# Vision transformer layer: patch embedding, gated attention, routed and anchor expert feed-forward

A Trainium2 kernel in raw Bass, and a series of changes to it. Each change is traced through the code, then its result is given.

The kernel handles 1184 tokens as 11 tiles in three blocks: patch embedding, normalisation, q/k/v and gate projections, masked attention without a softmax, and an output projection. For each block the tensor engine computes routing logits in PSUM, the scalar engine applies the Sigmoid, and the vector engine's `choose` keeps the best groups and experts. The gpsimd engine scatters token rows into per-list rows in DRAM, and 112 list tiles (87 routed, 25 anchor) are then gathered, transposed, multiplied by weights held in `W`, weighted, and added by accumulating DMAs into four DRAM chains `sums_d`. The chains are loaded back, added to `h` and stored. Ordering is by explicit semaphores and each engine's own queue order: counters such as `rt_ps` and `rt_ok` pass PSUM banks between engines, `step` orders dependent vector instructions, and `added` counts landed adds.

## The inputs

The reference program's inputs, by name, type and shape:

~~~text
x: float32 [32, 3, 96, 96]
cls_tok: float32 [1, 1, 256]
L0_tok_W: float32 [256, 768]
L0_tok_b: float32 [256]
L0_tok_pos_embd: float32 [1, 36, 256]
L0_attn_Wq: float32 [256, 256]
L0_attn_Wk: float32 [256, 256]
L0_attn_Wv: float32 [256, 256]
L0_attn_Wo: float32 [256, 256]
L0_attn_Wg1: float32 [256, 16]
L0_attn_Wg2: float32 [16, 256]
L0_attn_ln_w: float32 [256]
L0_attn_ln_b: float32 [256]
L0_ffn_gate_weight: float32 [32, 256]
L0_ffn_gate_bias: float32 [32]
L0_ffn_w_gate: float32 [32, 256, 128]
L0_ffn_w_up: float32 [32, 256, 128]
L0_ffn_w_down: float32 [32, 128, 256]
L0_ffn_shared_w_gate: float32 [256, 128]
L0_ffn_shared_w_up: float32 [256, 128]
L0_ffn_shared_w_down: float32 [128, 256]
L0_ffn_anchor_w_gate: float32 [16, 256, 64]
L0_ffn_anchor_w_up: float32 [16, 256, 64]
L0_ffn_anchor_w_down: float32 [16, 64, 256]
~~~

## The kernel

This version passes the check below. Parts that the changes do not touch are left out, as marked.

~~~python
from contextlib import ExitStack
import numpy as np
import concourse.bass as bass
from concourse import mybir
F32 = mybir.dt.float32
I32 = mybir.dt.int32
U32 = mybir.dt.uint32
ALU = mybir.AluOpType
ACT = mybir.ActivationFunctionType
AX = mybir.AxisListType
P = 128
D = 256
KC = D // P
IMAGES, PATCHES = 32, 36
SEQ = PATCHES + 1
TOKENS = IMAGES * SEQ
PC = 3 * 16 * 16 // P
HEADS, HD = 16, 16
TT = 3 * SEQ
TP = 112
TILES = [TT] * (IMAGES // 3) + [IMAGES % 3 * SEQ]
NT = len(TILES)
BLOCKS = [[0, 1, 2, 3], [4, 5, 6, 7], [8, 9, 10]]
BT = 4 * TT
EPS = 1e-5
EXPERTS, GROUPS, TOPK = 32, 4, 6
GE = EXPERTS // GROUPS
ANCHORS = 16
LISTS = EXPERTS + ANCHORS
CHOICES = TOPK + 1
ROUTED_SCALE, ANCHOR_ALPHA = 0.2, 0.1
HIDDEN, ANCHOR_HIDDEN = P, P // 2
UP_COLS, ANCHOR_UP_COLS = KC * 2 * HIDDEN, KC * 2 * ANCHOR_HIDDEN
WX, ANCHOR_WX = UP_COLS + D, ANCHOR_UP_COLS + D
W_COLS = EXPERTS * WX + ANCHORS * ANCHOR_WX
LIST_ROWS = TOKENS
DUMMY_ROW = LISTS * LIST_ROWS
ROW = D + LISTS + 1
ROUTED_TILES = (TOKENS * TOPK + EXPERTS * (P - 1)) // P
ANCHOR_TILES = (TOKENS + ANCHORS * (P - 1)) // P
XT = ROUTED_TILES + ANCHOR_TILES
CH = 4
FILL_ROW = NT * TP
SUM_ROWS = 11 * P
EARLY_COLS = 23276
PIECES = [(0, 4), (4, 8), (8, 10), (10, NT)]
assert FILL_ROW + P <= SUM_ROWS
TABLE_AFTER = 8
BIG = 3.0e38
assert CH == 4 and XT % CH == 0
def cols(t):
    return (t % 4) * TT
def build(nc, pt, wt, posr, brow, wqkv, wo, wg1, wg2, lnwb, gwt, gbias, sgu, sd, wx,
          ident_c, cmask_c, hmask_c, cs_c, before_c, small_c, out):
    with ExitStack() as ctx:
        def sb(name, shape, dt=F32):
            return ctx.enter_context(nc.sbuf_tensor(name, shape, dt))
        def sem(name):
            return ctx.enter_context(nc.semaphore(name))
        W = sb("W", [P, W_COLS])
        taken = [W_COLS - EARLY_COLS]
        late = [taken[0]]
        def early(shape):
            n = int(np.prod(shape))
            v = W[:, taken[0]:taken[0] + n]
            taken[0] += n
            assert taken[0] <= W_COLS
            if len(shape) == 2:
                return v.rearrange("p (a b) -> p a b", b=shape[1])
            if len(shape) == 3:
                return v.rearrange("p (a b c) -> p a b c", b=shape[1], c=shape[2])
            return v
# ... lines 73 to 118 left out
        mv = sb("mv", [P, 2, 4, 2])
        nwt = sb("nwt", [P, 4, 4])
        nwt_i = nwt[:, :, :].bitcast(I32)
        sig = sb("sig", [P, 4, EXPERTS])
        sc = sb("sc", [P, 4, EXPERTS])
        top8 = sb("top8", [P, 4 * GROUPS, 8])
        gs = sb("gs", [P, 3, 4 * GROUPS])
        cmp = sb("cmp", [P, 2, 4, GROUPS, GROUPS])
        tv = sb("tv", [P, 4, 8])
        ti = sb("ti", [P, 4, 8], U32)
        ai = sb("ai", [P, 4], U32)
        idx = sb("idx", [P, 4, CHOICES])
        chosen = sb("chosen", [P, 4, LISTS])
# ... lines 132 to 144 left out
        def later(n):
            v = e_sb[:, at[0]:at[0] + n]
            at[0] += n
            assert at[0] <= 2 * HEADS * TT
            return v
        G = later(4 * ROW).rearrange("p (u r) -> p u r", u=4)
        GT = later(2 * D).rearrange("p (u k s) -> p u k s", u=2, k=KC)
        S = later(2 * P).rearrange("p (u s) -> p u s", u=2)
        H = later(2 * P).rearrange("p (u s) -> p u s", u=2)
        HT = later(2 * P).rearrange("p (u s) -> p u s", u=2)
        UPW = sb("UPW", [P, 2, UP_COLS])
        Y = later(4 * D).rearrange("p (u s) -> p u s", u=4)
# ... lines 157 to 161 left out
        B = [ctx.enter_context(nc.psum_tensor(f"B{i}", [P, 512], F32)) for i in range(8)]
        rows_d = nc.dram_tensor("rows_d", [DUMMY_ROW + P, ROW], F32).ap()
        sums_d = [nc.dram_tensor(f"sums{c}_d", [SUM_ROWS, D], F32).ap() for c in range(CH)]
# ... lines 165 to 179 left out
        sgu_ps, ssilu_ok, sh_ok, shT_ps, shT_ok, sd_ps, hs_ok = (
            sem("sgu_ps"), sem("ssilu_ok"), sem("sh_ok"), sem("shT_ps"), sem("shT_ok"), sem("sd_ps"), sem("hs_ok"))
        g_ld = [sem(f"g_ld{u}") for u in range(4)]
        T_ps, gt_ok, U_ps, silu_ok, H_ok, upw_ok, D_ps, Y_ok = (
            sem("T_ps"), sem("gt_ok"), sem("U_ps"), sem("silu_ok"), sem("H_ok"), sem("upw_ok"), sem("D_ps"), sem("Y_ok"))
        added = [sem(f"added{c}") for c in range(CH)]
        meta_ok = sem("meta_ok")
        fin_ld = [(sem(f"fin_ld{q}a"), sem(f"fin_ld{q}b")) for q in range(len(PIECES))]
        fin_ok, fin_pair, out_st = sem("fin_ok"), sem("fin_pair"), sem("out_st")
        block = ctx.enter_context(nc.Block())
        def group_wait(eng, s, n):
            if n > 0:
                eng.wait_ge(s, n)
        def is_anchor(i, anchor):
            return i >= ROUTED_TILES if isinstance(i, int) else anchor
        def groups(eng, body):
            def straight(lo, hi):
                for i in range(lo, hi):
                    body(i, i, i >= ROUTED_TILES)
            def loop(lo, hi, anchor):
                with eng.Fori(lo // 4, hi // 4) as j:
                    for u in range(4):
                        body(4 * j + u, u + 4, anchor)
            last_routed = (ROUTED_TILES - 2) // 4 * 4
            first_anchor = -(-(ROUTED_TILES + 2) // 4) * 4
            straight(0, 4)
            loop(4, last_routed, False)
            straight(last_routed, first_anchor)
            loop(first_anchor, XT - 4, True)
            straight(XT - 4, XT)
        def entry(engine, q, i, top):
            return nc.values_load(table[0:1, q, bass.ds(i, 1)], engines=(engine,), min_val=0, max_val=top,
                                  skip_runtime_bounds_check_because="the table is computed within these bounds")
        def load_chunk(eng, c):
            eng.dma_start(w_patch[:, c, :], wt[:, c, :]).then_inc(chunk[c], 16)
            eng.dma_start(patches[:, 0, c, :], pt[:, c, 0:BT]).then_inc(chunk[c], 16)
        EMBED_BANK = [0, 1, 2, 3]
        EMBED_BANK_LATER = [7, 6, 7, 6]
        def up_bank(t):
            return B[(6 if t < 4 else 4) + t % 2]
        @block.sync
        def _(sp):
            def load_patches(b):
                n = sum(TILES[t] for t in BLOCKS[b])
                sp.dma_start(patches[:, b % 2, :, 0:n], pt[:, :, b * BT:b * BT + n]).then_inc(ld[f"patch{b}"], 16)
            for c in range(0, PC, 2):
                load_chunk(sp, c)
# ... lines 227 to 239 left out
            sp.dma_start(rows_d[0:DUMMY_ROW, :].rearrange("(l r) n -> r l n", r=LIST_ROWS)[0:P, :, :],
                         padrow[:, :].unsqueeze(1).to_broadcast([P, LISTS, ROW])).then_inc(empty, 16)
            sp.dma_start(W[:, 0:late[0]], wx[:, 0:late[0]]).then_inc(ld["lists"], 16)
            for c in range(CH):
                sp.dma_start(sums_d[c].rearrange("(a p) n -> p a n", p=P),
                             padrow[:, 0:D].unsqueeze(1).to_broadcast([P, SUM_ROWS // P, D])).then_inc(ini_d, 16)
            sp.dma_start(rows_d[DUMMY_ROW:DUMMY_ROW + P, :], padrow[:, :]).then_inc(ini_d, 16)
            sp.wait_ge(emb_ps, len(BLOCKS[0]))
            load_patches(2)
            def load_late(part):
                lo, hi = late[part], late[part + 1]
                sp.dma_start(W[:, lo:hi], wx[:, lo:hi]).then_inc(ld[f"late{part}"], 16)
            sp.wait_ge(h_emb, NT)
            load_late(0)
# ... lines 254 to 257 left out
            sp.wait_ge(scat, 16 * NT * TOPK)
            sp.wait_ge(ini_d, 16 * (CH + 1))
            sp.wait_ge(table_ok, 1)
            def load_rows(i, u, anchor):
                if isinstance(i, int) and i == ROUTED_TILES:
                    sp.wait_ge(scat_anchor, 16 * NT)
                if not isinstance(i, int) or i >= 4:
                    sp.wait_ge(T_ps, i - 3)
                    sp.wait_ge(meta_ok, i - 3)
                else:
                    sp.wait_ge(en_ok, 4 * NT)
                row = entry(mybir.EngineType.SP, 1, i, DUMMY_ROW)
                sp.dma_start(G[:, u % 4, :], rows_d[bass.ds(row, P), :]).then_inc(g_ld[u % 4], 16)
            groups(sp, load_rows)
            sp.wait_ge(D_ps, XT)
            for q, (lo, hi) in enumerate(PIECES):
                for c in range(CH):
                    if q == 0:
                        sp.wait_ge(added[c], 16 * (XT // CH))
                    sp.dma_start(sums[:, c, lo:hi, :], sums_d[c][lo * TP:hi * TP, :]
                                 .rearrange("(t p) n -> p t n", p=TP)).then_inc(fin_ld[q][c // 2], 16)
            out_v = out.rearrange("(t p) n -> p t n", p=TP)
            for q, (lo, hi) in enumerate(PIECES):
                sp.wait_ge(fin_ok, q + 1)
                sp.dma_start(out_v[:, lo:hi, :], h[0:TP, lo:hi, :]).then_inc(out_st, 16)
            sp.wait_ge(out_st, 16 * len(PIECES))
        @block.gpsimd
        def _(pool):
            pool.memset(ones[:, :], 1.0).then_inc(ini, 1)
            pool.memset(padrow[:, 0:ROW - 1], 0.0)
            pool.iota(padrow_i[:, ROW - 1:ROW], pattern=[[0, 1]], base=FILL_ROW, channel_multiplier=1).then_inc(ini, 1)
            pool.memset(xrow[:, :, D + EXPERTS:D + LISTS], ANCHOR_ALPHA)
            pool.iota(xrow_i[:, :, ROW - 1], pattern=[[TP, NT]], base=0, channel_multiplier=1).then_inc(ini, 1)
            pool.memset(h[:, :, :], 0.0).then_inc(ini, 1)
            pool.wait_ge(ini, 4)
            pool.wait_ge(ld["rest"], 16 * 11)
            def split_heads(t):
                n = TILES[t]
                pool.wait_ge(qkT_ok, t + 1)
                if t >= 2:
                    pool.wait_ge(en_ps, 4 * (t - 1))
                for k in range(KC):
                    pool.tensor_tensor(q_heads[:, t % 2, 8 * k:8 * k + 8, 0:n],
                                       qT[:, t % 2, k, 0:n].unsqueeze(1).to_broadcast([P, 8, n]),
                                       hmask[:, :].unsqueeze(2).to_broadcast([P, 8, n]), ALU.mult).then_inc(qh_ok, 1)
            def scatter(t, choices, done):
                n = TILES[t]
                for j in choices:
                    pool.indirect_dma_start(rows_d, bass.IndirectOffsetOnAxis(ap=slot[0:n, t, j:j + 1], axis=0),
                                            xrow[0:n, t, :], None).then_inc(done, 16)
            for b, tiles in enumerate(BLOCKS):
                for t in tiles:
                    split_heads(t)
                if b == 1:
                    pool.wait_ge(empty, 16)
                if b:
                    for t in BLOCKS[b - 1]:
                        pool.wait_ge(slot_ok, t + 1)
                        scatter(t, range(TOPK), scat)
                        scatter(t, [TOPK], scat_anchor)
            for t in BLOCKS[-1]:
                pool.wait_ge(slot_ok, t + 1)
                scatter(t, range(TOPK), scat)
            for t in BLOCKS[-1]:
                scatter(t, [TOPK], scat_anchor)
            def add_rows(i, u, anchor):
                c = u % CH
                pool.wait_ge(Y_ok, i + 1)
                pool.nop(nofuse=True)
                pool.indirect_dma_start(sums_d[c], bass.IndirectOffsetOnAxis(ap=tok[:, c:c + 1], axis=0),
                                        Y[:, c, :], None, compute_op=ALU.add).then_inc(added[c], 16)
            groups(pool, add_rows)
            for q, (lo, hi) in enumerate(PIECES):
                pool.wait_ge(fin_ld[q][1], 16 * 2)
                pool.tensor_tensor(sums[:, 2, lo:hi, :], sums[:, 2, lo:hi, :], sums[:, 3, lo:hi, :],
                                   ALU.add).then_inc(fin_pair, 1)
        @block.tensor
        def _(pe):
            def out_project(t):
                n = TILES[t]
                pe.wait_ge(ynT_ok, t + 1)
                if t >= 2:
                    pe.wait_ge(h2_ok, t - 1)
                for k in range(KC):
                    m = pe.matmul(B[4 + t % 2][0:n, 0:D], ynT[:, t % 2, k, 0:n], w_o[:, k, :],
                                  start=k == 0, stop=k == KC - 1)
                m.then_inc(wo_ps, 1)
            def route(t):
                n, r = TILES[t], t * TT
                pe.wait_ge(x2T_ok, t + 1)
                if t >= 2:
                    pe.wait_ge(rt_ok, t - 1)
                for k in range(KC):
                    m = pe.matmul(B[t % 2][0:n, 0:EXPERTS], x2T[:, k, r:r + n], w_route[:, k, :],
                                  start=k == 0, stop=k == KC - 1)
                m.then_inc(rt_ps, 1)
            def rank(t):
                n, at = TILES[t], t % 4 * P
                pe.wait_ge(ch_ok, t + 1)
                pe.matmul(B[7][0:n, at:at + LISTS], before[0:n, 0:n], chosen[0:n, t % 4, :], start=True, stop=True)
                pe.matmul(B[7][:, at + LISTS:at + 2 * LISTS], ones[0:n, :], chosen[0:n, t % 4, :],
                          start=True, stop=True).then_inc(rank_ps, 1)
            def embed(t, bank):
                n, b = TILES[t], t // 4
                pe.wait_ge(ld[f"patch{b}"], 16)
                for c in range(PC):
                    m = pe.matmul(B[bank][0:n, 0:D], patches[:, b % 2, c, cols(t):cols(t) + n], w_patch[:, c, :],
                                  start=c == 0, stop=c == PC - 1)
                m.then_inc(emb_ps, 1)
            def transpose2(bank, src, n, done):
                for k in range(KC):
                    m = pe.transpose(bank[:, k * TT:k * TT + n], src[0:n, k * P:(k + 1) * P], ident[0:n, 0:n])
                m.then_inc(done, 1)
            def project(t):
                n = TILES[t]
                for ps, lo, hi, done in ((B[4 + t % 2], 0, 2 * D, qk_ps), (B[6 + t % 2], 2 * D, 3 * D, v_ps)):
                    for k in range(KC):
                        m = pe.matmul(ps[0:n, 0:hi - lo], xnT[:, k, cols(t):cols(t) + n], w_qkv[:, k, lo:hi],
                                      start=k == 0, stop=k == KC - 1)
                    m.then_inc(done, 1)
                if t >= 2:
                    pe.wait_ge(gate_ok, t - 1)
                for k in range(KC):
                    m = pe.matmul(B[t % 2][0:HD, D:D + n], w_g1[:, k, :], xnT[:, k, cols(t):cols(t) + n],
                                  start=k == 0, stop=k == KC - 1)
                m.then_inc(g1_ps, 1)
            def gate(t):
                n = TILES[t]
                pe.wait_ge(g1_ok, t + 1)
                if t >= 2:
                    pe.wait_ge(gate_ok, t - 1)
                pe.matmul(B[t % 2][0:n, 0:D], g1T[:, t % 2, 0:n], w_g2[:, :], start=True, stop=True).then_inc(gate_ps, 1)
            def qk_transpose(t):
                n = TILES[t]
                pe.wait_ge(rope_ok, t + 1)
                if t >= 2:
                    pe.wait_ge(qkT_ok, t - 1)
                for k in range(2 * KC):
                    m = pe.transpose(B[2 + t % 2][:, k * TT:k * TT + n], qk[0:n, t % 4, k * P:(k + 1) * P],
                                     ident[0:n, 0:n])
                m.then_inc(qkT_ps, 1)
            def energies(t):
                n = TILES[t]
                for g in range(4):
                    i = 4 * t + g
                    if g % 2 == 0:
                        pe.wait_ge(qh_ok, 2 * t + g // 2 + 1)
                    if i >= 3:
                        pe.wait_ge(en_ok, i - 2)
                    pe.matmul(B[4 + i % 3][0:n, 0:4 * n], kT[:, t % 2, g // 2, 0:n],
                              q_heads[:, t % 2, 4 * g:4 * g + 4, 0:n],
                              start=True, stop=True).then_inc(en_ps, 1)
            def attend(t):
                n = TILES[t]
                pe.wait_ge(en_ok, 4 * t + 4)
                if t >= 2:
                    pe.wait_ge(og_ok, t - 1)
                for hd in range(HEADS):
                    m = pe.matmul(B[t % 2][0:n, hd * HD:(hd + 1) * HD], energy[0:n, t % 2, hd, 0:n],
                                  v_sb[0:n, t % 4, hd * HD:(hd + 1) * HD], start=True, stop=True)
                m.then_inc(av_ps, 1)
            def s_up(t):
                n, r = TILES[t], t * TT
                if t >= 2:
                    pe.wait_ge(sh_ok, t - 1)
                for k in range(KC):
                    m = pe.matmul(up_bank(t)[0:n, 0:D], x2T[:, k, r:r + n], w_sgu[:, k, :],
                                  start=k == 0, stop=k == KC - 1)
                m.then_inc(sgu_ps, 1)
            def s_transpose(t):
                n = TILES[t]
                pe.wait_ge(sh_ok, t + 1)
                if t >= 2:
                    pe.wait_ge(shT_ok, t - 1)
                pe.transpose(B[2 + t % 2][:, 0:n], H[0:n, t % 2, :], ident[0:n, 0:n]).then_inc(shT_ps, 1)
            def s_down(t):
                n = TILES[t]
                pe.wait_ge(shT_ok, t + 1)
                if t >= 2:
                    pe.wait_ge(hs_ok, t - 1)
                pe.matmul(B[t % 2][0:n, 0:D], HT[:, t % 2, 0:n], w_sd[:, :],
                          start=True, stop=True).then_inc(sd_ps, 1)
            for tiles, c in [(BLOCKS[0][:3], c) for c in range(PC)] + [(BLOCKS[0][3:], c) for c in range(PC)]:
                pe.wait_ge(chunk[c], 32)
# ... lines 442 to 448 left out
            for b, tiles in enumerate(BLOCKS):
                t0, t1 = tiles[0], tiles[-1] + 1
                for t in tiles:
                    pe.wait_ge(xn_ok, t + 1)
                    if t >= 2:
                        pe.wait_ge(xnT_ok, t - 1)
                    transpose2(B[2 + t % 2], xn[:, t % 4, :], TILES[t], xnT_ps)
                if b == 0:
                    pe.wait_ge(ld["rest"], 16 * 11)
                else:
                    pe.wait_ge(rt_ok, t0)
                for t in tiles:
                    pe.wait_ge(xnT_ok, t + 1)
                    if t >= 2:
                        pe.wait_ge(qk_ok, t - 1)
                        pe.wait_ge(v_ok, t - 1)
                        pe.wait_ge(g1_ok, t - 1)
                    project(t)
                    if t > t0:
                        gate(t - 1)
                    if t == t0 + 2:
# ... lines 470 to 487 left out
                if following:
                    if b:
                        pe.wait_ge(slot_ok, t0)
                    embed(t1, EMBED_BANK_LATER[0])
                attend(t1 - 1)
                if following:
                    embed(t1 + 1, EMBED_BANK_LATER[1])
                else:
                    pe.wait_ge(slot_ok, t0)
                    s_up(0)
                    s_up(1)
# ... lines 499 to 528 left out
            def table_rows():
                pe.wait_ge(cols_ok, 1)
                for q in range(3):
                    pe.matmul(B[6][0:1, q * P:(q + 1) * P], tcol[:, q:q + 1], ident[:, :], start=True, stop=True)
                pe.matmul(B[6][:, 3 * P:4 * P], ones[:, :], dups[:, :], start=True, stop=True).then_inc(table_ps, 1)
            pe.wait_ge(h2_ok, NT)
            pe.wait_ge(rt_ok, NT)
            s_transpose(2)
            s_transpose(3)
# ... lines 538 to 559 left out
            def turn_rows(i, u):
                pe.wait_ge(g_ld[u % 4], (i - u % 4) * 4 + 16)
                for k in range(KC):
                    m = pe.transpose(B[u % 2][:, k * P:(k + 1) * P], G[:, u % 4, k * P:(k + 1) * P], ident[:, :])
                m.then_inc(T_ps, 1)
            def up(i, u, anchor):
                pe.wait_ge(gt_ok, i + 1)
                pe.wait_ge(upw_ok, i + 1)
                parts = 1 if anchor else 2
                for m in range(parts):
                    for k in range(KC):
                        at = (k * parts + m) * P
                        mm = pe.matmul(B[2 + u % 2][:, m * P:(m + 1) * P], UPW[:, u % 2, at:at + P], GT[:, u % 2, k, :],
                                       start=k == 0, stop=k == KC - 1)
                mm.then_inc(U_ps, 1)
            def down(i, u, anchor):
                size, at = (ANCHOR_WX, ANCHOR_UP_COLS) if anchor else (WX, UP_COLS)
                e = entry(mybir.EngineType.PE, 0, i, W_COLS - size)
                pe.wait_ge(H_ok, i + 1)
                pe.matmul(B[6 + u % 2][:, 0:D], H[:, u % 2, :], W[:, bass.ds(e, size)][:, at:at + D],
                          start=True, stop=True).then_inc(D_ps, 1)
            def list_tile(i, u, anchor):
                up(i, u, anchor)
                if not isinstance(i, int) or i + 2 < XT:
                    turn_rows(i + 2, u + 2)
                if not isinstance(i, int) or i >= 1:
                    down(i - 1, u - 1, is_anchor(i - 1, anchor))
# ... lines 587 to 591 left out
        def _(act):
            for c in range(1, PC, 2):
                load_chunk(act, c)
            def gate_tanh(t):
                n = TILES[t]
                act.wait_ge(gate_ps, t + 1)
                act.activation(gate_th[0:n, t % 4, :], B[t % 2][0:n, 0:D], ACT.Tanh, scale=0.5).then_inc(gate_ok, 1)
            def copy2(dst, bank, n, s, v, done):
                act.wait_ge(s, v)
                act.copy(dst, bank[:, 0:KC * TT].rearrange("p (k t) -> p k t", k=KC)[:, :, 0:n]).then_inc(done, 1)
            def normal(dst, src, t, done):
                n = TILES[t]
                act.activation(dst, src, ACT.Identity, scale=nwt[0:n, 1, t % 4:t % 4 + 1],
                               bias=nwt[0:n, 3, t % 4:t % 4 + 1]).then_inc(done, 1)
            def s_silu(t):
                n = TILES[t]
                act.wait_ge(sgu_ps, t + 1)
                if t >= 2:
                    act.wait_ge(sh_ok, t - 1)
                act.activation(S[0:n, t % 2, :], up_bank(t)[0:n, 0:P], ACT.Silu).then_inc(ssilu_ok, 1)
            def s_copy(t):
                n = TILES[t]
                act.wait_ge(shT_ps, t + 1)
                if t >= 2:
                    act.wait_ge(sd_ps, t - 1)
                act.copy(HT[:, t % 2, 0:n], B[2 + t % 2][:, 0:n]).then_inc(shT_ok, 1)
            def qk_copy(t):
                n = TILES[t]
                act.wait_ge(qkT_ps, t + 1)
                if t >= 2:
                    act.wait_ge(en_ps, 4 * (t - 1))
                act.copy(qT[:, t % 2, :, 0:n], B[2 + t % 2][:, 0:KC * TT]
                         .rearrange("p (k t) -> p k t", k=KC)[:, :, 0:n])
                act.copy(kT[:, t % 2, :, 0:n], B[2 + t % 2][:, KC * TT:2 * KC * TT]
                         .rearrange("p (k t) -> p k t", k=KC)[:, :, 0:n]).then_inc(qkT_ok, 1)
            for b, tiles in enumerate(BLOCKS):
                t0, t1 = tiles[0], tiles[-1] + 1
                def x_copy(t):
                    copy2(xnT[:, :, cols(t):cols(t) + TILES[t]], B[2 + t % 2], TILES[t], xnT_ps, t + 1, xnT_ok)
                act.wait_ge(ln_ok, 3 * b + 1)
                if b:
                    act.wait_ge(ynT_ps, t0)
                for t in tiles:
                    normal(xn[0:TILES[t], t % 4, :], h[0:TILES[t], t, :], t, xn_ok)
                    if t > t0:
                        x_copy(t - 1)
                x_copy(t1 - 1)
                for t in tiles:
                    n = TILES[t]
                    act.wait_ge(qk_ps, t + 1)
                    act.activation(qk[0:n, t % 4, :], B[4 + t % 2][0:n, :], ACT.Silu).then_inc(qk_ok, 1)
                    act.wait_ge(v_ps, t + 1)
                    act.copy(v_sb[0:n, t % 4, :], B[6 + t % 2][0:n, 0:D]).then_inc(v_ok, 1)
                    act.wait_ge(g1_ps, t + 1)
# ... lines 646 to 655 left out
                def yn_copy(t):
                    n = TILES[t]
                    act.wait_ge(ynT_ps, t + 1)
                    if t >= 2:
                        act.wait_ge(wo_ps, t - 1)
                    for k in range(KC):
                        m = act.activation(ynT[:, t % 2, k, 0:n], B[2 + t % 2][:, k * TT:k * TT + n], ACT.Identity,
                                           scale=ln_wb[:, k, 0:1], bias=ln_wb[:, k, 1:2])
                    m.then_inc(ynT_ok, 1)
# ... lines 665 to 673 left out
                def x2_copy(t):
                    n, r = TILES[t], t * TT
                    copy2(x2T[:, :, r:r + n], B[2 + t % 2], n, x2T_ps, t + 1, x2T_ok)
# ... lines 677 to 681 left out
                act.wait_ge(ln_ok, 3 * b + 3)
                for t in tiles:
                    normal(xrow[0:TILES[t], t, 0:D], h[0:TILES[t], t, :], t, x2_ok)
                    if t > t0:
                        x2_copy(t - 1)
                x2_copy(t1 - 1)
                for t in tiles:
                    n = TILES[t]
                    act.wait_ge(rt_ps, t + 1)
                    if b:
                        act.wait_ge(ch_done, b)
                    act.activation(sig[0:n, t % 4, :], B[t % 2][0:n, 0:EXPERTS], ACT.Sigmoid).then_inc(rt_ok, 1)
            for t in (2, 3):
                s_copy(t)
            for t in (4, 5):
                s_silu(t)
            for t in range(6, NT):
                s_copy(t - 2)
# ... lines 700 to 702 left out
            def list_weights(i, anchor):
                size = ANCHOR_WX if anchor else WX
                return W[:, bass.ds(entry(mybir.EngineType.Activation, 0, i, W_COLS - size), size)]
            def copy_up(weights, u, anchor):
                n = ANCHOR_UP_COLS if anchor else UP_COLS
                act.copy(UPW[:, u % 2, 0:n], weights[:, 0:n]).then_inc(upw_ok, 1)
            def hidden_silu(i, u, anchor):
# ... lines 710 to 715 left out
                if ahead:
                    copy_up(weights, u + 2, is_anchor(i + 2, anchor))
                if not isinstance(i, int) or i >= 1:
                    weigh(i - 1, u - 1)
            def weigh(i, u):
                act.wait_ge(D_ps, i + 1)
                act.wait_ge(meta_ok, i + 1)
                if not isinstance(i, int) or i >= CH:
                    act.wait_ge(added[u % 4], (i - u % 4) * (16 // CH))
                act.copy(tok[:, u % 4:u % 4 + 1], tok_of[:, bass.ds(i, 1)])
                act.activation(Y[:, u % 4, :], B[6 + u % 2][:, 0:D], ACT.Copy, scale=wcol[:, bass.ds(i, 1)]).then_inc(Y_ok, 1)
            act.wait_ge(ld["lists"], 16)
            for part in range(3):
                act.wait_ge(ld[f"late{part}"], 16)
            act.wait_ge(table_ok, 1)
            copy_up(list_weights(0, False), 0, False)
# ... lines 732 to 735 left out
        def _(dve):
            count, norms = [0], [0]
            def step(ins):
                count[0] += 1
                ins.then_inc(dchain, 1)
                dve.wait_ge(dchain, count[0])
            def stat(src, t, w=0):
                n = TILES[t]
                step(dve.bn_stats(stats[0:n, t % 4, :], src))
                step(dve.bn_aggr(mv[0:n, w, t % 4, :], stats[0:n, t % 4, :]))
            def deviations(k, eps, w=0):
# ... lines 747 to 754 left out
                norms[0] += 1
                dve.scalar_tensor_tensor(nwt[:, 3, 0:k], mv[:, w, 0:k, 0], -1.0, y, ALU.mult, ALU.mult).then_inc(ln_ok, 1)
                dve.wait_ge(ln_ok, norms[0])
            def choose(b):
                t0, k, n = BLOCKS[b][0], len(BLOCKS[b]), TT
                t1 = t0 + k
                s, sct = sig[0:n, 0:k, :], sc[0:n, 0:k, :]
                g0, g1, g2 = (gs[0:n, q, 0:GROUPS * k] for q in range(3))
                by_group = sct.rearrange("p k (g e) -> p (k g) e", g=GROUPS)
                pair = [n, k, GROUPS, GROUPS]
                g0_t = g0.rearrange("p (k g) -> p k g", k=k)
                ahead, tie = cmp[0:n, 0, 0:k], cmp[0:n, 1, 0:k]
                dve.wait_ge(rt_ok, t1)
                if t0:
                    dve.wait_ge(rank_ps, t0)
                step(dve.tensor_tensor(sct, s, bias_rt[0:n, :].unsqueeze(1).to_broadcast([n, k, EXPERTS]), ALU.add))
                for g in range(GROUPS * k):
                    m = dve.max(top8[0:n, g, :], by_group[:, g, :])
                step(m)
                step(dve.tensor_tensor(g0, top8[0:n, 0:GROUPS * k, 0], top8[0:n, 0:GROUPS * k, 1], ALU.add))
                others, own = g0_t.unsqueeze(2).to_broadcast(pair), g0_t.unsqueeze(3).to_broadcast(pair)
                dve.tensor_tensor(ahead, others, own, ALU.is_gt)
                step(dve.tensor_tensor(tie, others, own, ALU.is_equal))
                step(dve.tensor_tensor(tie, tie, tri4[0:n, :].rearrange("p (a b) -> p a b", a=GROUPS)
                                       .unsqueeze(1).to_broadcast(pair), ALU.mult))
                step(dve.tensor_tensor(ahead, ahead, tie, ALU.add))
                step(dve.reduce_sum(g1.rearrange("p (k g) -> p k g", k=k), ahead, axis=AX.X))
                step(dve.tensor_scalar(g2, g1, 2.0, -BIG, ALU.is_ge, ALU.mult))
                step(dve.tensor_tensor(by_group, by_group, g2.unsqueeze(2).to_broadcast([n, GROUPS * k, GE]), ALU.add))
                for u in range(k):
                    m = dve.max(tv[0:n, u, :], sc[0:n, u, :])
                step(m)
                for u in range(k):
                    m = dve.max_index(ti[0:n, u, :], tv[0:n, u, :], sc[0:n, u, :])
                step(m)
# ... lines 790 to 796 left out
                for u in range(k):
                    dve.reduce_sum(chosen[0:n, u, :], oh[0:n, u].rearrange("p j e -> p e j"), axis=AX.X).then_inc(ch_ok, 1)
                dve.wait_ge(ch_ok, t1)
                w = xrow[0:n, t0:t1, D:D + EXPERTS]
# ... lines 801 to 805 left out
                dve.tensor_tensor(w, w, wsum[0:n, 1, 0:k].unsqueeze(2).to_broadcast([n, k, EXPERTS]),
                                  ALU.mult).then_inc(ch_done, 1)
                dve.wait_ge(ch_done, b + 1)
            def place(t, t1):
                n, at = TILES[t], t % 4 * P
# ... lines 811 to 818 left out
            def embedded(t, bank):
                n = TILES[t]
                dve.wait_ge(emb_ps, t + 1)
                dve.tensor_tensor(h[0:n, t, :], B[bank][0:n, 0:D], posb[0:n, :], ALU.add).then_inc(h_emb, 1)
                dve.wait_ge(h_emb, t + 1)
            def rope(t):
# ... lines 825 to 829 left out
                half = HD // 2
                def tab(i, lo, hi):
                    return cossin[0:n, i, lo:hi].unsqueeze(1).to_broadcast([n, 2 * HEADS, hi - lo])
                dve.tensor_tensor(a, q, tab(0, 0, HD), ALU.mult)
                dve.tensor_tensor(r_[:, :, 0:half], q[:, :, half:HD], tab(1, 0, half), ALU.mult)
                step(dve.tensor_tensor(r_[:, :, half:HD], q[:, :, 0:half], tab(1, half, HD), ALU.mult))
                dve.tensor_tensor(q, a, r_, ALU.add).then_inc(rope_ok, 1)
                dve.wait_ge(rope_ok, t + 1)
            def mask_energy(t):
# ... lines 839 to 841 left out
                for g in range(4):
                    i = 4 * t + g
                    dve.wait_ge(en_ps, i + 1)
                    dve.tensor_tensor(energy[0:n, t % 2, 4 * g:4 * g + 4, 0:n],
                                      B[4 + i % 3][0:n, 0:4 * n].rearrange("p (h t) -> p h t", h=4),
                                      causal[0:n, 0:n].unsqueeze(1).to_broadcast([n, 4, n]),
                                      ALU.mult).then_inc(en_ok, 1)
            def apply_gate(t):
                n = TILES[t]
                dve.wait_ge(av_ps, t + 1)
                dve.wait_ge(gate_ok, t + 1)
                dve.scalar_tensor_tensor(xn[0:n, t % 4, :], gate_th[0:n, t % 4, :], 1.0,
                                         B[t % 2][0:n, 0:D], ALU.add, ALU.mult).then_inc(og_ok, 1)
                dve.wait_ge(og_ok, t + 1)
                stat(xn[0:n, t % 4, :], t)
            def s_mult(t):
                n = TILES[t]
                dve.wait_ge(ssilu_ok, t + 1)
                if t >= 2:
                    dve.wait_ge(shT_ps, t - 1)
                dve.tensor_tensor(H[0:n, t % 2, :], S[0:n, t % 2, :], up_bank(t)[0:n, P:2 * P],
                                  ALU.mult).then_inc(sh_ok, 1)
            def s_add(t):
                n = TILES[t]
                dve.wait_ge(sd_ps, t + 1)
                dve.tensor_tensor(h[0:n, t, :], B[t % 2][0:n, 0:D], h[0:n, t, :], ALU.add).then_inc(hs_ok, 1)
            step(dve.memset(mv[:, :, :, :], 1.0))
            dve.wait_ge(ld["first"], 16 * 2)
# ... lines 870 to 878 left out
            for b, tiles in enumerate(BLOCKS):
# ... lines 880 to 903 left out
                for t in tiles:
                    n = TILES[t]
                    dve.wait_ge(wo_ps, t + 1)
                    dve.tensor_tensor(h[0:n, t, :], B[4 + t % 2][0:n, 0:D], h[0:n, t, :], ALU.add).then_inc(h2_ok, 1)
                    dve.wait_ge(h2_ok, t + 1)
                    stat(h[0:n, t, :], t)
# ... lines 910 to 922 left out
            def shared(t):
                s_mult(t)
                s_add(t - 2)
# ... lines 926 to 946 left out
            for col, of_list in ((start_c, starts), (over_c, counts), (base_c, base0), (weight_c, iota_l), (list_c, w_start)):
                step(dve.tensor_tensor(t5, mine, of_list, ALU.mult))
                step(dve.reduce_sum(col, t5, axis=AX.X))
            shared(7)
            step(dve.tensor_tensor(dup_c, pcol, start_c, ALU.subtract))
            step(dve.tensor_scalar(dup_c, dup_c, float(P), None, ALU.mult))
            step(dve.tensor_tensor(row_c, dup_c, over_c, ALU.min))
            step(dve.tensor_tensor(dup_c, dup_c, row_c, ALU.subtract))
            step(dve.tensor_tensor(row_c, row_c, base_c, ALU.add))
            step(dve.tensor_scalar(used_c, used_c, -float(DUMMY_ROW), float(DUMMY_ROW), ALU.mult, ALU.add))
            dve.tensor_tensor(row_c, row_c, used_c, ALU.add)
            dve.tensor_scalar(dups[:, :], ident[:, :], dup_c, None, ALU.mult)
            dve.tensor_scalar(weight_c, weight_c, float(D), None, ALU.add).then_inc(cols_ok, 1)
            for t in range(8, NT):
                shared(t)
                if t == TABLE_AFTER + 1:
                    dve.wait_ge(table_ps, 1)
                    dve.tensor_copy(table[:, :, :].rearrange("p a b -> p (a b)"), B[6][0:1, 0:3 * P])
                    dve.tensor_scalar(fresh[:, :], B[6][:, 3 * P:4 * P], pcol, None, ALU.is_le).then_inc(table_ok, 1)
                    dve.wait_ge(table_ok, 1)
            s_add(NT - 2)
            s_add(NT - 1)
            def take_rows(i, v):
                dyn = not isinstance(i, int)
                dve.wait_ge(T_ps, i + 1)
                if dyn or i >= 2:
                    dve.wait_ge(U_ps, i - 1)
                dve.tensor_copy(GT[:, v % 2, :, :].rearrange("p k s -> p (k s)"), B[v % 2][:, 0:D]).then_inc(gt_ok, 1)
                at = entry(mybir.EngineType.DVE, 2, i, ROW - 1)
                dve.tensor_tensor(wcol[:, bass.ds(i, 1)], G[:, v % 4, bass.ds(at, 1)], fresh[:, bass.ds(i, 1)], ALU.mult)
                dve.tensor_copy(tok_of[:, bass.ds(i, 1)], G_i[:, v % 4, ROW - 1:ROW]).then_inc(meta_ok, 1)
            def hidden(i, u, anchor):
                dve.wait_ge(silu_ok, i + 1)
# ... lines 980 to 984 left out
                else:
                    n = HIDDEN
                    ups = B[2 + u % 2][:, P:2 * P]
                dve.tensor_tensor(H[0:n, u % 2, :], S[0:n, u % 2, :], ups, ALU.mult).then_inc(H_ok, 1)
                if not isinstance(i, int) or i + 2 < XT:
                    take_rows(i + 2, u + 2)
            take_rows(0, 0)
            take_rows(1, 1)
            groups(dve, hidden)
            def add_sums(q, c):
                lo, hi = PIECES[q]
                return dve.tensor_tensor(h[0:TP, lo:hi, :], h[0:TP, lo:hi, :], sums[:, c, lo:hi, :], ALU.add)
            for q in range(len(PIECES)):
                dve.wait_ge(fin_ld[q][0], 16 * 2)
                step(add_sums(q, 0))
                step(add_sums(q, 1))
                dve.wait_ge(fin_pair, q + 1)
                add_sums(q, 2).then_inc(fin_ok, 1)
def host_layout(a):
    f = {k: np.asarray(v) for k, v in a.items()}
    def chunks(m):
        return m.reshape(-1, P, m.shape[-1]).transpose(1, 0, 2)
    x = f["x"].reshape(IMAGES, 3, 6, 16, 6, 16).transpose(1, 3, 5, 0, 2, 4).reshape(PC * P, IMAGES, PATCHES)
    patches = np.zeros((PC * P, IMAGES, SEQ), x.dtype)
    patches[:, :, 1:] = x
    pos = np.concatenate([f["cls_tok"][0], f["L0_tok_pos_embd"][0]], 0)
    bias = np.zeros((SEQ, D), pos.dtype)
    bias[1:] = f["L0_tok_b"]
    wq, wk, wv = f["L0_attn_Wq"], f["L0_attn_Wk"], f["L0_attn_Wv"]
    def lists(gate, up, down):
        n, _, hidden = gate.shape
        both = np.stack([m.reshape(n, KC, P, hidden).transpose(2, 0, 1, 3) for m in (gate, up)], 3)
        w = np.zeros((P, n, 2 * KC * hidden + D), gate.dtype)
        w[:, :, 0:2 * KC * hidden] = both.reshape(P, n, 2 * KC * hidden)
        w[0:hidden, :, 2 * KC * hidden:] = down.transpose(1, 0, 2)
        return w.reshape(P, -1)
    wx = np.concatenate([lists(f["L0_ffn_w_gate"], f["L0_ffn_w_up"], f["L0_ffn_w_down"]),
                         lists(f["L0_ffn_anchor_w_gate"], f["L0_ffn_anchor_w_up"], f["L0_ffn_anchor_w_down"])], 1)
    return dict(
        pt=chunks(patches.reshape(PC * P, TOKENS)), wt=chunks(f["L0_tok_W"].T),
        posr=np.tile(pos, (3, 1)), brow=np.tile(bias, (3, 1)),
        wqkv=chunks(np.concatenate([wq, wk, wv], 1)), wo=chunks(f["L0_attn_Wo"]), wg1=chunks(f["L0_attn_Wg1"]),
        wg2=f["L0_attn_Wg2"], lnwb=chunks(np.stack([f["L0_attn_ln_w"], f["L0_attn_ln_b"]], 1)),
        gwt=chunks(f["L0_ffn_gate_weight"].T), gbias=np.tile(f["L0_ffn_gate_bias"], (P, 1)),
        sgu=chunks(np.concatenate([f["L0_ffn_shared_w_gate"], f["L0_ffn_shared_w_up"]], 1)),
        sd=f["L0_ffn_shared_w_down"], wx=wx)
# ... lines 1031 to 1049 left out
def kernel(**inputs):
# ... lines 1051 to 1054 left out
    for name, a in {**host_layout(inputs), **constants()}.items():
        a = np.ascontiguousarray(a)
        arrays[f"in_{name}"] = a
        args[name] = nc.dram_tensor(f"in_{name}", a.shape, mybir.dt.from_np(a.dtype), kind="ExternalInput").ap()
    out = nc.dram_tensor("out_h", (FILL_ROW, D), F32, kind="ExternalOutput").ap()
# ... lines 1060 to 1064 left out
~~~

## The check

Each version is built for the chip and then run in the instruction-level simulator with its race detector on. The run must end, and the outputs must be finite and agree with the reference within bounds. A version can fail by a data race (a PSUM bank conflict among them), a semaphore race, a deadlock, NaN or inf, wrong values, a read of memory that it has not written, or a refusal by the build. The simulator fills memory that was never written with NaN and refuses most reads of bytes that still belong to an earlier tile.

## Change 1, to the kernel above

~~~diff
--- before.py
+++ after.py
@@ -455,8 +455,6 @@
                     transpose2(B[2 + t % 2], xn[:, t % 4, :], TILES[t], xnT_ps)
                 if b == 0:
                     pe.wait_ge(ld["rest"], 16 * 11)
-                else:
-                    pe.wait_ge(rt_ok, t0)
                 for t in tiles:
                     pe.wait_ge(xnT_ok, t + 1)
                     if t >= 2:
~~~

The change drops the `rt_ok` wait that the tensor engine made before the projections of every block after the first. Two things are to be checked: whether the `xn_ok` and `xnT_ok` waits still place the previous block's Sigmoid reads of `B[t % 2]` before `project` and `gate` write those banks, and whether every remaining wait between `route` and those reads still keeps the two engines off one bank.

The removed line made the tensor engine wait until `rt_ok` reached 4, and later 8. On the scalar engine a block's Sigmoids are the last instructions of its loop pass; the next pass issues `normal(xn[...])`, which increments `xn_ok`, and `x_copy`, which increments `xnT_ok`. The Trainium skill's page on PSUM states that ScalarE's queue is strict FIFO and that an increment attached to an engine instruction fires on its completion. `project(4)` writes `B[0]` after `pe.wait_ge(xnT_ok, t + 1)`, a count of 5, and the fifth increment is that of `x_copy(4)`, queued behind the Sigmoids of tiles 0 to 3. `gate(4)` follows `project(5)`. Block 2 has the same chain with a count of 9. The reads therefore precede the writes.

Inside a block, `route(t)` waits for `rt_ok` at t - 1 once t is 2 or more, so Sigmoid t - 2, the last routing reader of `B[t % 2]`, has finished. Sigmoid t waits for `rt_ps` at t + 1, and `route(t + 1)` writes the other bank. The two engines stay off one bank, and a dropped wait closes no circle.

Verdict: it passes the check.

Result: the version passed the check.

## Change 2, on top of change 1

This one passes the check and is taken as given; a later change starts from it.

~~~diff
--- before.py
+++ after.py
@@ -122,7 +122,7 @@
         sig = sb("sig", [P, 4, EXPERTS])
         sc = sb("sc", [P, 4, EXPERTS])
         top8 = sb("top8", [P, 4 * GROUPS, 8])
-        gs = sb("gs", [P, 3, 4 * GROUPS])
+        gs = sb("gs", [P, 4, 4 * GROUPS])
         cmp = sb("cmp", [P, 2, 4, GROUPS, GROUPS])
         tv = sb("tv", [P, 4, 8])
         ti = sb("ti", [P, 4, 8], U32)
@@ -217,6 +217,9 @@
         EMBED_BANK_LATER = [7, 6, 7, 6]
         def up_bank(t):
             return B[(6 if t < 4 else 4) + t % 2]
+        def logits(t):
+            at = t % 4 * EXPERTS
+            return B[0][0:TILES[t], at:at + EXPERTS]
         @block.sync
         def _(sp):
             def load_patches(b):
@@ -345,10 +348,8 @@
             def route(t):
                 n, r = TILES[t], t * TT
                 pe.wait_ge(x2T_ok, t + 1)
-                if t >= 2:
-                    pe.wait_ge(rt_ok, t - 1)
                 for k in range(KC):
-                    m = pe.matmul(B[t % 2][0:n, 0:EXPERTS], x2T[:, k, r:r + n], w_route[:, k, :],
+                    m = pe.matmul(logits(t), x2T[:, k, r:r + n], w_route[:, k, :],
                                   start=k == 0, stop=k == KC - 1)
                 m.then_inc(rt_ps, 1)
             def rank(t):
@@ -377,6 +378,8 @@
                     m.then_inc(done, 1)
                 if t >= 2:
                     pe.wait_ge(gate_ok, t - 1)
+                if t == BLOCKS[t // 4][0] and t:
+                    pe.wait_ge(rt_ok, t)
                 for k in range(KC):
                     m = pe.matmul(B[t % 2][0:HD, D:D + n], w_g1[:, k, :], xnT[:, k, cols(t):cols(t) + n],
                                   start=k == 0, stop=k == KC - 1)
@@ -622,6 +625,12 @@
                          .rearrange("p (k t) -> p k t", k=KC)[:, :, 0:n])
                 act.copy(kT[:, t % 2, :, 0:n], B[2 + t % 2][:, KC * TT:2 * KC * TT]
                          .rearrange("p (k t) -> p k t", k=KC)[:, :, 0:n]).then_inc(qkT_ok, 1)
+            def scores(b):
+                if b:
+                    act.wait_ge(ch_done, b)
+                act.wait_ge(rt_ps, BLOCKS[b][-1] + 1)
+                for t in BLOCKS[b]:
+                    act.activation(sig[0:TILES[t], t % 4, :], logits(t), ACT.Sigmoid).then_inc(rt_ok, 1)
             for b, tiles in enumerate(BLOCKS):
                 t0, t1 = tiles[0], tiles[-1] + 1
                 def x_copy(t):
@@ -634,6 +643,8 @@
                     if t > t0:
                         x_copy(t - 1)
                 x_copy(t1 - 1)
+                if b:
+                    scores(b - 1)
                 for t in tiles:
                     n = TILES[t]
                     act.wait_ge(qk_ps, t + 1)
@@ -683,12 +694,7 @@
                     if t > t0:
                         x2_copy(t - 1)
                 x2_copy(t1 - 1)
-                for t in tiles:
-                    n = TILES[t]
-                    act.wait_ge(rt_ps, t + 1)
-                    if b:
-                        act.wait_ge(ch_done, b)
-                    act.activation(sig[0:n, t % 4, :], B[t % 2][0:n, 0:EXPERTS], ACT.Sigmoid).then_inc(rt_ok, 1)
+            scores(len(BLOCKS) - 1)
             for t in (2, 3):
                 s_copy(t)
             for t in (4, 5):
@@ -757,7 +763,7 @@
                 t0, k, n = BLOCKS[b][0], len(BLOCKS[b]), TT
                 t1 = t0 + k
                 s, sct = sig[0:n, 0:k, :], sc[0:n, 0:k, :]
-                g0, g1, g2 = (gs[0:n, q, 0:GROUPS * k] for q in range(3))
+                g0, g1, g2, g3 = (gs[0:n, q, 0:GROUPS * k] for q in range(4))
                 by_group = sct.rearrange("p k (g e) -> p (k g) e", g=GROUPS)
                 pair = [n, k, GROUPS, GROUPS]
                 g0_t = g0.rearrange("p (k g) -> p k g", k=k)
@@ -777,8 +783,10 @@
                                        .unsqueeze(1).to_broadcast(pair), ALU.mult))
                 step(dve.tensor_tensor(ahead, ahead, tie, ALU.add))
                 step(dve.reduce_sum(g1.rearrange("p (k g) -> p k g", k=k), ahead, axis=AX.X))
-                step(dve.tensor_scalar(g2, g1, 2.0, -BIG, ALU.is_ge, ALU.mult))
-                step(dve.tensor_tensor(by_group, by_group, g2.unsqueeze(2).to_broadcast([n, GROUPS * k, GE]), ALU.add))
+                step(dve.tensor_scalar(g2, g1, 2.0, None, ALU.is_lt))
+                step(dve.tensor_scalar(g3, g2, BIG, -BIG, ALU.mult, ALU.add))
+                step(dve.tensor_tensor(by_group, by_group, g2.unsqueeze(2).to_broadcast([n, GROUPS * k, GE]), ALU.mult))
+                step(dve.tensor_tensor(by_group, by_group, g3.unsqueeze(2).to_broadcast([n, GROUPS * k, GE]), ALU.add))
                 for u in range(k):
                     m = dve.max(tv[0:n, u, :], sc[0:n, u, :])
                 step(m)
~~~

## Change 3, to the kernel above

This one passes the check and is taken as given; a later change starts from it.

~~~diff
--- before.py
+++ after.py
@@ -40,6 +40,7 @@
 ANCHOR_TILES = (TOKENS + ANCHORS * (P - 1)) // P
 XT = ROUTED_TILES + ANCHOR_TILES
 CH = 4
+LAST_TILES = XT - 8
 FILL_ROW = NT * TP
 SUM_ROWS = 11 * P
 EARLY_COLS = 23276
@@ -48,6 +49,10 @@
 TABLE_AFTER = 8
 BIG = 3.0e38
 assert CH == 4 and XT % CH == 0
+def chain_of(i):
+    return i % CH if i < LAST_TILES else i % 2
+def landed(i):
+    return 16 * sum(chain_of(j) == chain_of(i) for j in range(i + 1))
 def cols(t):
     return (t % 4) * TT
 def build(nc, pt, wt, posr, brow, wqkv, wo, wg1, wg2, lnwb, gwt, gbias, sgu, sd, wx,
@@ -205,8 +210,8 @@
             straight(0, 4)
             loop(4, last_routed, False)
             straight(last_routed, first_anchor)
-            loop(first_anchor, XT - 4, True)
-            straight(XT - 4, XT)
+            loop(first_anchor, LAST_TILES, True)
+            straight(LAST_TILES, XT)
         def entry(engine, q, i, top):
             return nc.values_load(table[0:1, q, bass.ds(i, 1)], engines=(engine,), min_val=0, max_val=top,
                                   skip_runtime_bounds_check_because="the table is computed within these bounds")
@@ -269,13 +274,14 @@
                 row = entry(mybir.EngineType.SP, 1, i, DUMMY_ROW)
                 sp.dma_start(G[:, u % 4, :], rows_d[bass.ds(row, P), :]).then_inc(g_ld[u % 4], 16)
             groups(sp, load_rows)
-            sp.wait_ge(D_ps, XT)
-            for q, (lo, hi) in enumerate(PIECES):
-                for c in range(CH):
-                    if q == 0:
-                        sp.wait_ge(added[c], 16 * (XT // CH))
-                    sp.dma_start(sums[:, c, lo:hi, :], sums_d[c][lo * TP:hi * TP, :]
-                                 .rearrange("(t p) n -> p t n", p=TP)).then_inc(fin_ld[q][c // 2], 16)
+            sp.wait_ge(D_ps, ROUTED_TILES)
+            for pair, chains in enumerate(((2, 3), (0, 1))):
+                for c in chains:
+                    sp.wait_ge(added[c], landed(XT - 1 - (chain_of(XT - 1) != c) if c < 2 else LAST_TILES - CH + c))
+                for q, (lo, hi) in enumerate(PIECES):
+                    for c in chains:
+                        sp.dma_start(sums[:, c, lo:hi, :], sums_d[c][lo * TP:hi * TP, :]
+                                     .rearrange("(t p) n -> p t n", p=TP)).then_inc(fin_ld[q][pair], 16)
             out_v = out.rearrange("(t p) n -> p t n", p=TP)
             for q, (lo, hi) in enumerate(PIECES):
                 sp.wait_ge(fin_ok, q + 1)
@@ -321,16 +327,12 @@
             for t in BLOCKS[-1]:
                 scatter(t, [TOPK], scat_anchor)
             def add_rows(i, u, anchor):
-                c = u % CH
+                c = chain_of(i) if isinstance(i, int) else u % CH
                 pool.wait_ge(Y_ok, i + 1)
                 pool.nop(nofuse=True)
-                pool.indirect_dma_start(sums_d[c], bass.IndirectOffsetOnAxis(ap=tok[:, c:c + 1], axis=0),
-                                        Y[:, c, :], None, compute_op=ALU.add).then_inc(added[c], 16)
+                pool.indirect_dma_start(sums_d[c], bass.IndirectOffsetOnAxis(ap=tok[:, u % 4:u % 4 + 1], axis=0),
+                                        Y[:, u % 4, :], None, compute_op=ALU.add).then_inc(added[c], 16)
             groups(pool, add_rows)
-            for q, (lo, hi) in enumerate(PIECES):
-                pool.wait_ge(fin_ld[q][1], 16 * 2)
-                pool.tensor_tensor(sums[:, 2, lo:hi, :], sums[:, 2, lo:hi, :], sums[:, 3, lo:hi, :],
-                                   ALU.add).then_inc(fin_pair, 1)
         @block.tensor
         def _(pe):
             def out_project(t):
@@ -720,8 +722,12 @@
             def weigh(i, u):
                 act.wait_ge(D_ps, i + 1)
                 act.wait_ge(meta_ok, i + 1)
-                if not isinstance(i, int) or i >= CH:
+                if not isinstance(i, int):
                     act.wait_ge(added[u % 4], (i - u % 4) * (16 // CH))
+                elif i >= CH:
+                    act.wait_ge(added[chain_of(i - 4)], landed(i - 4))
+                    if chain_of(i) == chain_of(i - 2):
+                        act.wait_ge(added[chain_of(i)], landed(i - 2))
                 act.copy(tok[:, u % 4:u % 4 + 1], tok_of[:, bass.ds(i, 1)])
                 act.activation(Y[:, u % 4, :], B[6 + u % 2][:, 0:D], ACT.Copy, scale=wcol[:, bass.ds(i, 1)]).then_inc(Y_ok, 1)
             act.wait_ge(ld["lists"], 16)
@@ -953,8 +959,9 @@
             step(dve.tensor_tensor(row_c, dup_c, over_c, ALU.min))
             step(dve.tensor_tensor(dup_c, dup_c, row_c, ALU.subtract))
             step(dve.tensor_tensor(row_c, row_c, base_c, ALU.add))
-            step(dve.tensor_scalar(used_c, used_c, -float(DUMMY_ROW), float(DUMMY_ROW), ALU.mult, ALU.add))
-            dve.tensor_tensor(row_c, row_c, used_c, ALU.add)
+            step(dve.tensor_scalar(used_c, used_c, -1.0, 1.0, ALU.mult, ALU.add))
+            dve.scalar_tensor_tensor(row_c, used_c, float(DUMMY_ROW), row_c, ALU.mult, ALU.add)
+            dve.scalar_tensor_tensor(list_c, used_c, float(EXPERTS * WX), list_c, ALU.mult, ALU.add)
             dve.tensor_scalar(dups[:, :], ident[:, :], dup_c, None, ALU.mult)
             dve.tensor_scalar(weight_c, weight_c, float(D), None, ALU.add).then_inc(cols_ok, 1)
             for t in range(8, NT):
@@ -994,12 +1001,15 @@
             def add_sums(q, c):
                 lo, hi = PIECES[q]
                 return dve.tensor_tensor(h[0:TP, lo:hi, :], h[0:TP, lo:hi, :], sums[:, c, lo:hi, :], ALU.add)
-            for q in range(len(PIECES)):
-                dve.wait_ge(fin_ld[q][0], 16 * 2)
-                step(add_sums(q, 0))
-                step(add_sums(q, 1))
-                dve.wait_ge(fin_pair, q + 1)
-                add_sums(q, 2).then_inc(fin_ok, 1)
+            for pair, (c0, c1) in enumerate(((2, 3), (0, 1))):
+                for q in range(len(PIECES)):
+                    dve.wait_ge(fin_ld[q][pair], 16 * 2)
+                    step(add_sums(q, c0))
+                    m = add_sums(q, c1)
+                    if pair:
+                        m.then_inc(fin_ok, 1)
+                    else:
+                        step(m)
 def host_layout(a):
     f = {k: np.asarray(v) for k, v in a.items()}
     def chunks(m):
~~~

## Change 4, on top of change 3

This one passes the check and is taken as given; a later change starts from it.

~~~diff
--- before.py
+++ after.py
@@ -190,7 +190,7 @@
         added = [sem(f"added{c}") for c in range(CH)]
         meta_ok = sem("meta_ok")
         fin_ld = [(sem(f"fin_ld{q}a"), sem(f"fin_ld{q}b")) for q in range(len(PIECES))]
-        fin_ok, fin_pair, out_st = sem("fin_ok"), sem("fin_pair"), sem("out_st")
+        fin_ok, out_st = sem("fin_ok"), sem("out_st")
         block = ctx.enter_context(nc.Block())
         def group_wait(eng, s, n):
             if n > 0:
~~~

## Change 5, on top of change 2

~~~diff
--- before.py
+++ after.py
@@ -628,8 +628,8 @@
             def scores(b):
                 if b:
                     act.wait_ge(ch_done, b)
-                act.wait_ge(rt_ps, BLOCKS[b][-1] + 1)
                 for t in BLOCKS[b]:
+                    act.wait_ge(rt_ps, t + 1)
                     act.activation(sig[0:TILES[t], t % 4, :], logits(t), ACT.Sigmoid).then_inc(rt_ok, 1)
             for b, tiles in enumerate(BLOCKS):
                 t0, t1 = tiles[0], tiles[-1] + 1
~~~

The change replaces the single `rt_ps` wait for a whole block in `scores` with one wait before each tile's Sigmoid. Two things are to be checked: whether `route` for a later tile can never write `B[0]` while a Sigmoid reads an earlier tile's logits there, and whether a later `start=True` matmul in `B[0]` leaves the finished logits of earlier tiles intact.

In the version it starts from, `route(t)` waits only for `x2T_ok`, and `logits(t)` puts every tile of a block in `B[0]`, at columns `t % 4 * EXPERTS`. With the new line the Sigmoid of tile t may start once `rt_ps` is t + 1, when only the tiles up to t are sure to be routed.

For the last block the call `scores(len(BLOCKS) - 1)` directly follows `x2_copy(10)`. The Sigmoid of tile 8 waits for `rt_ps` at 9, which `route(8)` supplies. `route(9)` needs `x2T_ok` at 10, which `x2_copy(9)`, earlier on the scalar engine, supplies. Neither waits for the other: the tensor engine can write columns 32 to 63 of `B[0]` while the Sigmoid reads columns 0 to 31, both on partitions 0 to 110. The Trainium skill's PSUM page states that two engines on one bank and quadrant collide, even at disjoint columns.

The `start=True` matmul clears written-bits over the bank but not data, by that page, and tile 8's two matmuls are finished, so its logits survive in the bank. The unordered access remains, and it is a data race.

Verdict: it fails with a data race.

Result: the version failed with a data race.

~~~text
PsumBankConflict: PSUM bank conflict (core 0): Activation READ(B0) and the earlier PE WRITE(B0) both use PSUM bank 0, partitions 0-31, and nothing orders them: the earlier instruction is PE instruction #543 and engine Activation is only synchronized with PE instructions through #541. Two engines may not access one 2048-byte PSUM bank within the same 32-partition quadrant at the same time, reads included and whether or not their bytes overlap (here partitions 0-110 on PE and 0-110 on Activation): the bank is one single-ported RAM per partition and the hardware does not arbitrate. On trn2 the NEFF runs to completion and NRT reports TRAINIUM_NC_ERROR_TYPE_PSUM_COLLISION (NRT_EXEC_COMPLETED_WITH_ERR, code 1004), a colliding read can return corrupted data and a colliding Activation or DVE write is mostly dropped; measured for every pairing of a PE write, an Activation read or write and a DVE read or write in one block, clean across quadrants and across banks. Order the two with a semaphore wait, or put them on different banks. (neuron-cc's scheduler fences such pairs, in a pass concourse does not run; Tile serializes the accesses to each PSUM bank.)
[cut]
~~~

## Change 6, to the kernel above

~~~diff
--- before.py
+++ after.py
@@ -122,7 +122,7 @@
         sig = sb("sig", [P, 4, EXPERTS])
         sc = sb("sc", [P, 4, EXPERTS])
         top8 = sb("top8", [P, 4 * GROUPS, 8])
-        gs = sb("gs", [P, 3, 4 * GROUPS])
+        gs = sb("gs", [P, 4, 4 * GROUPS])
         cmp = sb("cmp", [P, 2, 4, GROUPS, GROUPS])
         tv = sb("tv", [P, 4, 8])
         ti = sb("ti", [P, 4, 8], U32)
@@ -759,7 +759,7 @@
                 t0, k, n = BLOCKS[b][0], len(BLOCKS[b]), TT
                 t1 = t0 + k
                 s, sct = sig[0:n, 0:k, :], sc[0:n, 0:k, :]
-                g0, g1, g2 = (gs[0:n, q, 0:GROUPS * k] for q in range(3))
+                g0, g1, g2, g3 = (gs[0:n, q, 0:GROUPS * k] for q in range(4))
                 by_group = sct.rearrange("p k (g e) -> p (k g) e", g=GROUPS)
                 pair = [n, k, GROUPS, GROUPS]
                 g0_t = g0.rearrange("p (k g) -> p k g", k=k)
@@ -779,8 +779,10 @@
                                        .unsqueeze(1).to_broadcast(pair), ALU.mult))
                 step(dve.tensor_tensor(ahead, ahead, tie, ALU.add))
                 step(dve.reduce_sum(g1.rearrange("p (k g) -> p k g", k=k), ahead, axis=AX.X))
-                step(dve.tensor_scalar(g2, g1, 2.0, -BIG, ALU.is_ge, ALU.mult))
-                step(dve.tensor_tensor(by_group, by_group, g2.unsqueeze(2).to_broadcast([n, GROUPS * k, GE]), ALU.add))
+                step(dve.tensor_scalar(g2, g1, 2.0, None, ALU.is_lt))
+                step(dve.tensor_scalar(g3, g2, BIG, -BIG, ALU.mult, ALU.add))
+                step(dve.tensor_tensor(by_group, by_group, g2.unsqueeze(2).to_broadcast([n, GROUPS * k, GE]), ALU.mult))
+                step(dve.tensor_tensor(by_group, by_group, g3.unsqueeze(2).to_broadcast([n, GROUPS * k, GE]), ALU.add))
                 for u in range(k):
                     m = dve.max(tv[0:n, u, :], sc[0:n, u, :])
                 step(m)
~~~

The change enlarges `gs` to four planes and masks dropped groups in `choose` by a multiply with `g2` and an add of `g3`. Two things are to be checked: whether `g2` and `g3` leave kept scores exact and put dropped scores below all of them, and whether each `step` orders the writes of `g2`, `g3` and `by_group` before the instructions that read them.

`g2` is 1.0 where `g1` is below 2.0 and 0.0 elsewhere. `g3` is `g2 * BIG - BIG`: for a kept group 3.0e38 - 3.0e38, which is exactly 0, and for a dropped group 0 - 3.0e38. The multiply leaves a kept score as it is and turns a dropped one into zero; the add then gives the kept score plus 0 and, for the dropped one, -3.0e38, which fp32 holds as a finite value. A kept score is a Sigmoid plus a bias, far above that. Kept scores are exact and every dropped one lies below them.

The unpacking takes planes 0 to 3 of `gs`, which now has four, each with 16 columns for `GROUPS * k` of at most 16. The write of `g1` and the four new instructions are each wrapped in `step`, which increments `dchain` on the instruction and waits for that count before the next is issued. So `g2` is complete before `g3` and the multiply read it, `g3` before the add, and `by_group`, a view of `sc`, before `dve.max` reads `sc`. Nothing is read early.

Verdict: it passes the check.

Result: the version passed the check.

## Change 7, on top of change 4

~~~diff
--- before.py
+++ after.py
@@ -210,8 +210,8 @@
             straight(0, 4)
             loop(4, last_routed, False)
             straight(last_routed, first_anchor)
-            loop(first_anchor, LAST_TILES, True)
-            straight(LAST_TILES, XT)
+            loop(first_anchor, XT - 4, True)
+            straight(XT - 4, XT)
         def entry(engine, q, i, top):
             return nc.values_load(table[0:1, q, bass.ds(i, 1)], engines=(engine,), min_val=0, max_val=top,
                                   skip_runtime_bounds_check_because="the table is computed within these bounds")
~~~

The change lets the anchor loop in `groups` run to `XT - 4` again, so that after it only the last four tiles are written out straight. Two things are to be checked: whether the counts that `weigh` awaits through `landed` match the adds issued on each `added` semaphore, and whether the sync engine's waits on `added[2]` and `added[3]` cover every add to those chains before `sums` is loaded.

`chain_of` sends tiles 104 to 111 to chains 0 and 1 in turn, and `landed` counts by it. With the loop running to 108, tiles 104 to 107 reach `add_rows` with a register for `i`, so `c` is `u % CH`: chains 0, 1, 2 and 3. Chain 0 then holds the adds of tiles 0, 4, ..., 104, which is 27 adds or 432. `weigh(108)` has an integer `i`, and `chain_of(108)` equals `chain_of(106)`, both 0, so it waits for `added[0]` at `landed(106)`, 28 × 16 = 448. Tile 106 was added on chain 2. The next add on chain 0 is tile 108's, and `add_rows` first waits for `Y_ok` at 109, a count that only `weigh(108)` supplies, after its wait. ACT waits for gpsimd, and gpsimd for ACT.

The sync engine waits for 26 × 16 = 416 on chains 2 and 3, which would now receive 27 adds each, so its waits do not cover tiles 106 and 107. That second fault reaches `out` only through `fin_ok`, incremented after the loads that need `added[0]` at 480. Chain 0 stops at 432, so the run deadlocks before any wrong sum reaches `out`.

Verdict: it deadlocks.

Result: the version deadlocked.

~~~text
DeadlockException: Deadlock detected!
simulate(): machine quiescent with 12 timeline(s) still parked — deadlock:
  Core 0: PL waits for ACT, ACT waits for PL.
  The program has branches, so an instruction said to be still to come may never run.
  Core 0: PL is stuck at I-870 (EventSemaphore, just before kernel.py:333): Y_ok (Sem179) is 108 and must be >= 109. ACT I-3236 (Activation, kernel.py:732) would add 1, but comes 1 instruction after I-3235, where ACT is stuck; 3 more instructions would add to it.
  Core 0: ACT is stuck at I-3235 (TensorCopy, kernel.py:731): added0 (Sem180) is 432 and must be >= 448. PL I-873 (DMACopy, kernel.py:333) would add 16, but comes 2 instructions after I-870, where PL is stuck; 1 more instruction would add to it.
[cut]
~~~
